# A change to a kernel

A Trainium2 kernel in raw Bass. Each change is traced through the code before it is run; then its result is given, and at the end why.

## The inputs

From the reference program:

~~~python
kernel_name = 'mk_lm_tower_d1_tok_ids1024_r4_fa41df'
~~~

The reference program's inputs, by name, type and shape:

~~~text
x: int32 [16, 256]
L0_tok_emb: float32 [8000, 256]
L0_tok_w_q: float32 [256, 256]
L0_tok_w_k: float32 [256, 256]
L0_tok_w_v: float32 [256, 256]
L0_tok_pos_enc: float32 [512, 256]
L0_attn_ln_w: float32 [256]
L0_attn_ln_b: float32 [256]
L0_attn_in_proj_w: float32 [1288, 256]
L0_attn_conv_w: float32 [768, 4]
L0_attn_conv_b: float32 [768]
L0_attn_dt_bias: float32 [8]
L0_attn_A_log: float32 [8]
L0_attn_D: float32 [8]
L0_attn_norm_w: float32 [512]
L0_attn_out_proj_w: float32 [256, 512]
L0_ffn_w_router: float32 [256, 8]
L0_ffn_w1: float32 [8, 256, 1024]
L0_ffn_w2: float32 [8, 1024, 256]
L0_ffn_bias: float32 [1, 1, 256]
~~~

## The kernel

This version passes the check below. Parts that the changes do not touch are left out, as marked.

~~~python
import concourse.bass as bass
from concourse import mybir
from contextlib import ExitStack
F32 = mybir.dt.float32
F32R = mybir.dt.float32r
BF16 = mybir.dt.bfloat16
I32 = mybir.dt.int32
U32 = mybir.dt.uint32
ALU = mybir.AluOpType
ACT = mybir.ActivationFunctionType
AX = mybir.AxisListType
P = 128
# ... lines 13 to 20 left out
    def __init__(self, sem, steps=1, credit=0):
        self.sem, self.steps, self.credit = sem, steps, credit
    def __getitem__(self, p):
        return self.sem
    def now(self, r, p, step=None):
        step = self.steps if step is None else step
        return r.value(2 * self.steps, self.credit - 2 * self.steps + p * self.steps + step)
    def before(self, r, p):
        assert self.credit == 2 * self.steps
        return r.value(2 * self.steps, (p - 1) * self.steps)
# ... lines 31 to 35 left out
    def now(self, r, p):
        return r.value(self.per_turn, self.credit)
    def before(self, r, p):
        assert self.credit == self.per_turn
        return r.value(self.per_turn, 0)
class Chain:
    def __init__(self, eng, sem, links, r=None, p=0, times=2):
        self.eng, self.sem, self.links, self.count = eng, sem, links, 0
        self.r, self.p, self.times = r, p, times
    def mark(self, ins):
        self.count += 1
        ins.then_inc(self.sem, 1)
        return self.count
    def wait(self, count=None):
        self.eng.wait_ge(self.sem, self.value(self.count if count is None else count))
# ... lines 51 to 69 left out
def lm_block(nc, tokens, emb, w_qT, w_kT, w_v, pos_encT, ln_w, ln_b, in_wT, conv_w, conv_b, dt_bias, A_log,
             D_skip, norm_w, out_wT, w_router, w1, w2, bias, out, slots_dram):
    N_TILES = tokens.shape[1]
    T = N_TILES * P
    VOCAB, DM = emb.shape
    KD = DM // P
    L = 2 * P
    NB = T // L
    PAIRS = NB // 2
    DI = out_wT.shape[0]
    NH = dt_bias.shape[1]
    HD = DI // NH
    KI = DI // P
    NS = P
    CC = DI + 2 * NS
    MC = CC // P
    TAPS = conv_w.shape[2]
    NE = w_router.shape[2]
    FF = w1.shape[1]
    KF = FF // P
    CAP = 2 * T // NE
    NSLOT = NE * CAP
    JS = CAP // P
    GW = 4 * P
    NG = CAP // GW
    ROW = slots_dram.shape[1]
    C_W0, C_E0, C_TOK = DM, DM + 2, DM + 3
    assert (L, KD, MC, NS, TAPS) == (256, 2, 6, 128, 4) and NH * P == 1024 and NE == 8 and HD * NH == 4 * P
    FRONT_LINKS, BACK_LINKS, RESIDUAL_LINKS, ROUTING_LINKS, MOE_LINKS, N_EARLY, N_SMALL = 29, 4, 4, 14, 3, 2, 10
    with ExitStack() as ctx:
        def sb(name, shape, dt=F32, c=ctx):
            return c.enter_context(nc.sbuf_tensor(name, shape, dt))
        def sem(name):
            return ctx.enter_context(nc.semaphore(name))
# ... lines 104 to 106 left out
            return DmaSignal([sem(f"{name}{p}") for p in range(2)], per_turn, credit)
# ... lines 108 to 113 stand in the diff
        staged = w_raw[:, :, :].rearrange("p w n -> p (w n)")
        w_in = staged[:, 0:W_IN].rearrange("p (k n) -> p k n", k=KD)
        wqk_in = staged[:, W_IN:W_IN + 2 * KD * DM].rearrange("p (s k n) -> p s k n", s=2, k=KD)
# ... lines 117 to 129 left out
        w_in_hi = fb("w_in_hi", [P, KD, in_wT.shape[1]], F32R)
        w_in_lo = fb("w_in_lo", [P, KD, in_wT.shape[1]], F32R)
        w_dt = fb("w_dt", [P, KD, NH])
        w_out = fb("w_out", [P, KI, DM])
# ... lines 134 to 144 left out
        bias_b = fb("bias_b", [P, DM])
# ... lines 146 to 160 left out
        hT = [t[:, :, :] for t in hn]
# ... lines 162 to 164 left out
        xc = pair("xc", [P, MC, L])
        sz = pair("sz", [P, KD, DI])
        xs = pair("xs", [P, KD, DI])
        xdt = pair("xdt", [P, KD, DI])
        seg_hi, seg = shared(("seg_hi", [P, KD, NH, P], F32R), ("seg", [P, KD, NH, P]))
        seg_lo, y, yT = shared(("seg_lo", [P, KD, NH, P], F32R), ("y", [P, KD, DI]), ("yT", [P, KD, KI, P]))
# ... lines 171 to 174 left out
        h2 = pair("h2", [P, KD, DM])
        hb = pair("hb", [P, KD, DM])
        rows = pair("rows", [P, KD, ROW])
        v2T = pair("v2T", [P, KD, L])
# ... lines 179 to 184 left out
        dt_ = pair("dt_", [P, KD, NH]); a_ = pair("a_", [P, KD, NH])
        a_hi = pair("a_hi", [P, KD, NH], F32R); a_lo = pair("a_lo", [P, KD, NH], F32R)
        ea = pair("ea", [P, NH]); edec = pair("edec", [P, NH])
        ss = pair("ss", [P, KD]); msq = pair("msq", [P, KD]); rms = pair("rms", [P, KD])
# ... lines 189 to 198 left out
        eb = lambda name, shape, dt=F32: sb(name, shape, dt, second)
        w_hi = [eb(f"w_hi{q}", [P, 2, KD * FF], F32R) for q in range(2)]
        w_lo = [eb(f"w_lo{q}", [P, 2, KD * FF], F32R) for q in range(2)]
        xe = [eb(f"xe{q}", [P, JS, ROW]) for q in range(2)]
        xe_hi = [eb(f"xe_hi{g}", [P, KD, GW], F32R) for g in range(2)]
        xe_lo = [eb(f"xe_lo{g}", [P, KD, GW], F32R) for g in range(2)]
# ... lines 205 to 208 left out
        base = eb("base", [P, JS, DM])
        e_now = eb("e_now", [P, 1])
        is_first = [eb(f"is_first{q}", [P, JS]) for q in range(2)]
        wd = [eb(f"wd{q}", [P, JS]) for q in range(2)]
        w_slot = [eb(f"w_slot{q}", [P, JS]) for q in range(2)]
        tok_slot = [eb(f"tok_slot{q}", [P, JS], I32) for q in range(2)]
        second.close()
        bank = [[ctx.enter_context(nc.psum_tensor(f"bank{p}{i}", [P, 512], F32)) for i in range(4)]
                for p in range(2)]
        s_qk = sem("s_qk")
        s_early = sem("s_early")
        s_small = sem("s_small")
        s_win = [sem(f"s_win{k}") for k in range(KD)]
# ... lines 222 to 228 stand in the diff
        s_below = sem("s_below")
# ... lines 230 to 236 left out
        s_dump = sem("s_dump")
# ... lines 238 to 252 left out
        xs_psum = signal("xs_psum", 2); xs_ready = signal("xs_ready", 2); xdt_ready = signal("xdt_ready", 2)
# ... lines 254 to 258 left out
        y_ready = signal("y_ready", 2); ss_ready = signal("ss_ready")
# ... lines 260 to 264 left out
        hb_stored = dma_signal("hb_stored", 16, 16)
# ... lines 266 to 276 left out
        w1_split = sem("w1_split")
# ... lines 278 to 283 stand in the diff
        xe_split = sem("xe_split")
# ... lines 285 to 290 left out
        added = sem("added")
# ... lines 292 to 300 left out
        def bc(ap, shape):
            return ap.to_broadcast(shape)
        GROUPS = (2, 0, 1)
# ... lines 304 to 312 stand in the diff
        y_bank = bank[1][2:4]
        block = ctx.enter_context(nc.Block(no_gpsimd_drain=True))
        @block.sync
        def _(sp):
            sp.dma_start(tok_all[:, 0:N_TILES], tokens).then_inc(s_tok, 16)
            sp.dma_start(wqk_in[:, 0, :, :], w_qT.rearrange("(k p) n -> p k n", p=P)).then_inc(s_qk, 16)
            sp.dma_start(wqk_in[:, 1, :, :], w_kT.rearrange("(k p) n -> p k n", p=P)).then_inc(s_qk, 16)
            sp.dma_start(posT[:, :, :], pos_encT).then_inc(s_early, 16)
            sp.dma_start(wv[:, :, :], w_v.rearrange("(k p) n -> p k n", p=P)).then_inc(s_early, 16)
            sp.wait_ge(gathered[0], gathered.per_turn)
# ... lines 323 to 331 left out
            for dst, src in small:
                sp.dma_start(dst, src).then_inc(s_small, 16)
            sp.wait_ge(s_template, 1)
            for loaded in s_win:
                sp.wait_ge(loaded, 16)
            sp.wait_ge(s_wout, 16)
# ... lines 338 to 345 stand in the diff
                         w1[0:DM, :].rearrange("(k p) f -> p k f", p=P)).then_inc(w_loaded, 16)
            sp.dma_start(w_raw[:, 1, :].rearrange("p (k f) -> p k f", k=KF),
                         w2[0:FF, :].rearrange("(k p) f -> p k f", p=P)).then_inc(w_loaded, 16)
            with sp.Fori(1, PAIRS + 1) as reg:
                r = Turn(reg)
                for p in range(2):
                    sp.wait_ge(hb_ready[p], hb_ready.now(r, p))
                    sp.dma_start(out[bass.ds(r.value(2 * L, p * L - 2 * L), L), :]
                                 .rearrange("(k p) n -> p k n", p=P), hb[p][:, :, :]).then_inc(hb_stored[p], 16)
# ... lines 355 to 378 left out
            with sp.Fori(1, NE // 2) as r:
                for q in range(2):
# ... lines 381 to 383 left out
                    sp.wait_ge(slot_info, e)
                    load_slots(e + 1, q)
            load_weights(NE - 1)
            sp.wait_ge(added, 16 * NE * JS)
            sp.wait_ge(expert_added, 2 + NE)
        @block.gpsimd
        def _(pool):
            g = nc.gpsimd
            g.memset(zero_row[:, :], 0.0)
# ... lines 393 to 398 stand in the diff
            pool.wait_ge(s_mask0, 1)
            g.affine_select(out=ident[:, :], in_=ident[:, :], compare_op=ALU.not_equal, fill=1.0, base=0,
                            pattern=[[-1, P]], channel_multiplier=1)
            g.affine_select(out=tri[:, :], in_=tri[:, :], compare_op=ALU.is_ge, fill=0.0, base=0,
                            pattern=[[1, P]], channel_multiplier=-1)
            g.affine_select(out=below[:, :], in_=below[:, :], compare_op=ALU.is_gt, fill=0.0, base=0,
                            pattern=[[-1, P]], channel_multiplier=1)
            g.affine_select(out=before_b[:, :], in_=before_b[:, :], compare_op=ALU.is_gt, fill=0.0, base=0,
                            pattern=[[1, P]], channel_multiplier=-1)
            g.iota(e_iota[:, :], pattern=[[1, NE]], base=0, channel_multiplier=0,
                   allow_small_or_imprecise_dtypes=True)
            g.iota(tok_iota[:, :], pattern=[[P, KD]], base=0, channel_multiplier=1).then_inc(s_masks, 1)
            g.iota(zero_row[:, C_TOK:C_TOK + 1].bitcast(I32), pattern=[[0, 1]], base=T,
                   channel_multiplier=1).then_inc(s_template, 1)
# ... lines 413 to 425 left out
            for p in range(2):
                pool.sem_inc(hb_stored[p], hb_stored.credit)
# ... lines 428 to 430 left out
            for k in range(KD):
# ... lines 432 to 440 stand in the diff
                g.tensor_tensor(w_out[:, :, :], w_out[:, :, :], bc(nw[:, :].unsqueeze(2), [P, KI, DM]), ALU.mult)\
# ... lines 442 to 481 left out
            def with_bias(r, p):
                pool.wait_ge(hb_stored[p], hb_stored.before(r, p))
                pool.wait_ge(h2_ready[p], h2_ready.now(r, p))
                g.tensor_tensor(hb[p][:, :, :], h2[p][:, :, :], bc(bias_b[:, :].unsqueeze(1), [P, KD, DM]),
                                ALU.add).then_inc(hb_ready[p], 1)
            def describe_rows(t, p):
                hold(pool, tok_next[p], tok_next.now(t, p, 0))
                hold(pool, ohs_ready[p], ohs_ready.now(t, p))
                g.tensor_copy(rows[p][:, :, C_TOK].bitcast(I32), tok_iota[:, :])
                g.tensor_copy(rows[p][:, :, C_E0], topf[p][:, :, 0])
                g.tensor_tensor(rows[p][:, :, C_W0:C_W0 + 2], top[p][:, :, 0:2],
                                bc(linv[p][:, :].unsqueeze(2), [P, KD, 2]), ALU.mult).then_inc(row_info[p], 1)
                g.tensor_tensor(tok_iota[:, :], tok_iota[:, :], tok_step[:, :], ALU.add).then_inc(tok_next[p], 1)
# ... lines 495 to 504 left out
            def free_rows(t, p):
                pool.wait_ge(scattered[p], scattered.now(t, p))
                pool.sem_inc(rows_free[p], 1)
            def half(p, f, b, t, nf, final=False):
                q = 1 - p
                if not f:
                    if b:
# ... lines 512 to 514 left out
                        pool.wait_ge(y_ready[q], y_ready.now(b, q))
                        with_bias(Turn(b.reg, b.shift - 1), q)
# ... lines 517 to 533 stand in the diff
                if not final:
# ... lines 535 to 570 left out
            def fetch_sums():
                for j in range(JS):
                    g.indirect_dma_start(base[:, j, :], None, out,
                                         bass.IndirectOffsetOnAxis(ap=tok_slot[1][:, j:j + 1], axis=0))\
                        .then_inc(fetched[j * 2 // JS], 16)
                for part in fetched:
                    pool.wait_ge(part, 16 * (JS // 2))
            def write_sums():
                pool.wait_ge(summed_up, 1)
                for j in range(JS):
                    if j >= JS // 2:
# ... lines 582 to 588 stand in the diff
                if last:
                    pool.wait_ge(slot_info, NE)
# ... lines 591 to 596 left out
        def _(act):
            sc = nc.scalar
# ... lines 599 to 601 left out
            def copy(dst, src, signal_, func=ACT.Copy, **kw):
                sc.activation(dst, src, func, **kw).then_inc(signal_, 1)
# ... lines 604 to 671 left out
            def decay(r, p, i):
                act.wait_ge(seg_psum[p], seg_psum.now(r, p, i + 1))
                c, half_ = i // 2, i % 2
                copy(seg[p][:, c, 4 * half_:4 * half_ + 4, :].rearrange("p h l -> p (h l)"),
                     bank[p][SEG_BANK[i]][:, :], decay_ready[p], ACT.Exp)
# ... lines 677 to 693 stand in the diff
            def transposed_rows(t, p):
                act.wait_ge(v2T_psum[p], v2T_psum.now(t, p))
                copy(flat(v2T[p][:, :, :]), bank[p][2][:, :], v2T_ready[p])
# ... lines 697 to 699 left out
            def half(p, f, b, t, nf, final=False):
                q = 1 - p
                if b and not f:
# ... lines 703 to 708 left out
                    x_rows(b, q, 0)
# ... lines 710 to 723 stand in the diff
                    return
# ... lines 725 to 772 left out
                    last_tap(f, p, 2)
# ... lines 774 to 779 stand in the diff
                if m == 0:
                    act.wait_ge(w_loaded, n * 32)
                    act.wait_ge(y_psum, n * JS)
# ... lines 783 to 785 left out
            def experts(r, last):
                for g in range(2 * NG):
# ... lines 788 to 797 left out
                    if last and g == 2 * NG - 2:
                        for j in (2, 3):
                            act.wait_ge(ye_ready, 2 + JS * (NE - 1) + j)
                            act.wait_ge(y_psum, Y0 + JS * (NE - 1) + j + 1)
                            sc.activation(ye[1][:, j, :], y_bank[j % 2][:, 0:DM], ACT.Copy,
# ... lines 803 to 808 stand in the diff
            vc = nc.vector
            def flat(t):
                return t.rearrange("p a b -> p (a b)")
            def heads(t):
                return t.rearrange("p (h d) -> p h d", h=NH)
# ... lines 814 to 816 left out
            prep.wait()
# ... lines 818 to 825 left out
            def embedded(r, p):
                dve.wait_ge(xT_psum[p], xT_psum.now(r, p))
                vc.scalar_tensor_tensor(out=flat(xT[p][:, :, :]), in0=bank[p][3][:, :], scalar=float(DM) ** 0.5,
# ... lines 829 to 837 stand in the diff
                routing = Chain(dve, routing_chain, ROUTING_LINKS, t, p)
                def norm_stats(ch, p, src, st6, mean_var):
                    for c in range(KD):
                        last = ch.mark(vc.bn_stats(st6[:, c, :], src[:, c, :]))
                    hold(dve, ch.sem, ch.value(last))
                    for c in range(KD):
                        last = ch.mark(vc.bn_aggr(mean_var[:, c, :], st6[:, c, :]))
                    ch.wait()
# ... lines 846 to 927 left out
                def segment_inputs(r, p, part, a_part):
# ... lines 929 to 932 left out
                    if part is seg_lo:
                        ins.then_inc(seg_in[p], 1)
                def mask_scores(r, p, where):
# ... lines 936 to 941 stand in the diff
                                     bc(dt_[p][:, c, :].unsqueeze(2), [P, NH, HD]), ALU.mult).then_inc(xdt_ready[p], 1)
                def decay_scores(r, p, c):
                    dve.wait_ge(decay_ready[p], decay_ready.now(r, p, 2 * c + 2))
                    dve.wait_ge(edec_ready[p], edec_ready.now(r, p))
                    dve.wait_ge(gm_ready[p], gm_ready.now(r, p))
                    vc.tensor_tensor(seg[p][:, c, :, :], seg[p][:, c, :, :], bc(gm[p][:, c, :].unsqueeze(1), [P, NH, P]),
                                     ALU.mult).then_inc(m_ready[c][p], 1)
# ... lines 949 to 961 left out
                def second_y(r, p):
                    back.wait(carried_y.last)
                    dve.wait_ge(skip_ready[p], skip_ready.now(r, p, 2))
                    back.mark(vc.tensor_tensor(y[p][:, 1, :], y[p][:, 1, :], xs[p][:, 1, :], ALU.add))
                    back.wait()
                    dve.wait_ge(yd_psum[p], yd_psum.now(r, p))
                    own = back.mark(vc.tensor_tensor(y[p][:, 1, :], bank[p][YD_BANK[1]][:, :], y[p][:, 1, :], ALU.add))
                    gated(r, p, 1, own)
                def mean_square(r, p):
# ... lines 971 to 982 stand in the diff
                def residual_norm(r, p):
                    own = Chain(dve, residual_chain, RESIDUAL_LINKS, r, p)
                    hold(dve, h2_ready[p], h2_ready.now(r, p))
                    norm_stats(own, p, h2[p], stats2[p], mv2[p])
# ... lines 987 to 994 stand in the diff
                    logits = bank[p][3][:, 0:KD * NE].rearrange("p (c e) -> p c e", c=KD)
                    routing.mark(vc.tensor_reduce(lmax[p][:, :], logits, AX.X, ALU.max, negate=True))
                    routing.wait()
# ... lines 998 to 1018 left out
                def slots_of(t, p):
# ... lines 1020 to 1027 left out
                    routing.wait(summed)
# ... lines 1029 to 1031 left out
                    routing.wait(kept)
                    placed = routing.mark(vc.scalar_tensor_tensor(out=sl[p][:, :], in0=sl[p][:, :],
                                                                  scalar=-float(NSLOT), in1=valid[p][:, :],
# ... lines 1035 to 1040 stand in the diff
                        routing.wait()
                q = 1 - p
                if b and not f:
                    mask_scores(b, q, p)
# ... lines 1045 to 1060 stand in the diff
                    count_choices(p)
                    back.close()
# ... lines 1063 to 1075 left out
                if f and not b:
                    dve.wait_ge(s_small, 16 * N_SMALL)
                    dve.wait_ge(s_nega, 1)
                    prep.mark(vc.tensor_scalar(neg_a[:, :], neg_a[:, :], -1.0, None, ALU.mult))
                    prep.wait()
                if t:
# ... lines 1082 to 1091 stand in the diff
                    split_hT(f, p)
                if b:
                    second_y(b, q)
                if f:
# ... lines 1096 to 1101 stand in the diff
                    conv(f, p, 0)
                if t:
# ... lines 1104 to 1106 left out
                if b:
                    mean_square(b, q)
# ... lines 1109 to 1115 stand in the diff
                    back.close()
                if t:
# ... lines 1118 to 1120 left out
            dve.sem_inc(xe_split, 1)
# ... lines 1122 to 1134 left out
            def experts(r, last):
                def slot_infos(e, q):
                    ch = Chain(dve, moe_chain_sem, MOE_LINKS, e, q)
# ... lines 1138 to 1142 left out
                    ch.wait()
                    ch.mark(vc.tensor_tensor(wd[q][:, :], wd[q][:, :], is_first[q][:, :], ALU.mult))
                    ch.wait()
                    vc.tensor_tensor(w_slot[q][:, :], wd[q][:, :], xe[q][:, :, C_W0 + 1], ALU.add)
                    vc.tensor_scalar(e_now[:, :], e_now[:, :], 1.0, None, ALU.add)
                    ch.mark(vc.tensor_copy(tok_slot[q][:, :], xe[q][:, :, C_TOK].bitcast(I32)))
                    hold(dve, ch.sem, ch.value(ch.count))
                    dve.sem_inc(slot_info, 1)
                    ch.close()
                def split_x(g):
                    dve.wait_ge(xeT_psum, r * (2 * NG) + (g + 1 - 2 * NG))
                    for k in range(KD):
                        vc.tensor_copy(xe_hi[g % 2][:, k, :], x_bank[k][:, :]).then_inc(x_half, 1)
                    for k in range(KD):
                        dve.wait_ge(x_half, r * (2 * NG * KD) + (g * KD + k + 1 - 2 * NG * KD))
                        ins = vc.tensor_tensor(xe_lo[g % 2][:, k, :], x_bank[k][:, :], xe_hi[g % 2][:, k, :].bitcast(F32),
                                               ALU.subtract)
                    ins.then_inc(xe_split, 1)
# ... lines 1161 to 1166 left out
                def weigh(g):
                    q, half = g // NG, g % NG
                    for n in range(2 if last and g == 2 * NG - 2 else 4):
# ... lines 1170 to 1172 left out
                        if last and g == 2 * NG - 1 and n == 0:
                            dve.wait_ge(fetched[1], 16 * (JS // 2))
                        dve.wait_ge(y_psum, r * (2 * JS) + (Y0 + 4 * g + n + 1 - 2 * JS))
# ... lines 1176 to 1179 left out
                        else:
                            ins = vc.tensor_scalar(ye[q][:, j, :], y_bank[n % 2][:, 0:DM], w_slot[q][:, j:j + 1], None,
# ... lines 1182 to 1188 stand in the diff
                for g in range(2 * NG):
# ... lines 1190 to 1193 left out
                    if last and g == 2 * NG - 2:
                        dve.wait_ge(fetched[0], 16 * (JS // 2))
                        dve.wait_ge(ye_ready, 2 + JS * (NE - 1) + JS // 2)
# ... lines 1197 to 1205 left out
        def _(pe):
            te = nc.tensor
            def keep_clock(spare, times):
                for _ in range(times):
                    te.matmul(bank[spare][1][:, 0:P], ident[:, :], ident[:, :], start=True, stop=True)
# ... lines 1211 to 1218 left out
            def transposes(p, b, srcs):
                for n, src in enumerate(srcs):
                    ins = te.transpose(bank[p][b][:, n * P:(n + 1) * P], src, ident[:, :])
                return ins
# ... lines 1223 to 1226 left out
            def half(p, f, b, t, nf, final=False):
# ... lines 1228 to 1247 left out
                def attend(r, p):
# ... lines 1249 to 1259 left out
                def project(p, dst, transposed, k, tokens_, columns, first_, last_):
# ... lines 1261 to 1263 left out
                    for n, (h_, w_) in enumerate(pairs_):
                        ins = te.matmul(dst, *((w_, h_) if transposed else (h_, w_)), start=first_ and n == 0,
# ... lines 1266 to 1273 stand in the diff
                            ins = te.matmul(bank[p][1][:, c * NH:(c + 1) * NH], hT[p][:, k, c * P:(c + 1) * P],
# ... lines 1275 to 1308 left out
                def segment_sums(r, p, i):
# ... lines 1310 to 1317 left out
                    if i == 3:
                        pe.wait_ge(xs_ready[p], xs_ready.now(r, p, 1))
                        pe.wait_ge(xdt_ready[p], xdt_ready.now(r, p, 1))
                    for part in (seg_hi, seg_lo):
                        ins = te.matmul(bank[p][SEG_BANK[i]][:, :], below_r[:, :],
# ... lines 1323 to 1335 stand in the diff
                    pe.wait_ge(bs_ready[p], bs_ready.now(r, p))
                    pe.wait_ge(xdec_ready[p], xdec_ready.now(r, p))
                    te.matmul(bank[p][3][:, :], bs[p][:, :], xdec[p][:, :], start=True, stop=True)\
                        .then_inc(state_psum[p], 1)
# ... lines 1340 to 1346 stand in the diff
                                        xdt[p][:, c, h * HD:(h + 1) * HD], start=True, stop=True)
                    ins.then_inc(yd_psum[p], 1)
# ... lines 1349 to 1353 left out
                def to_yT(r, p, c):
# ... lines 1355 to 1372 stand in the diff
                        pe.wait_ge(v_ready[p], v_ready.now(f, p))
                    transposes(p, 2, [rows[p][:, c, k * P:(k + 1) * P] for k in range(KD) for c in range(KD)])\
                        .then_inc(v2T_psum[p], 1)
                def route(t, p):
# ... lines 1377 to 1382 left out
                def choices_before(t, p):
                    pe.wait_ge(ohs_ready[p], ohs_ready.now(t, p))
                    for c in range(KD):
                        dst = bank[p][3][:, CHOICES + c * NE:CHOICES + (c + 1) * NE]
                        te.matmul(dst, before_b[:, :], ohs[p][:, c, :], start=True, stop=False)
                        for cc in range(c):
                            te.matmul(dst, ones_b[:, :], ohs[p][:, cc, :], start=False, stop=False)
                        ins = te.matmul(dst, ones_b[:, :], oh_sum[:, :], start=False, stop=True)
                    ins.then_inc(pos_psum[p], 1)
                q = 1 - p
                if b and not f:
                    project_z(b, q, 0)
                    project_z(b, q, 1)
# ... lines 1396 to 1406 stand in the diff
                    chunk_state(b, q)
                    own_chunk(b, q, 0)
# ... lines 1409 to 1426 stand in the diff
                    choices_before(t, p)
# ... lines 1428 to 1462 left out
                if not b:
                    keep_clock(q, FILL["hT"])
                if f:
# ... lines 1466 to 1475 stand in the diff
                if f:
# ... lines 1477 to 1503 left out
            def experts(r, last):
# ... lines 1505 to 1526 left out
                def second_product(g):
                    q = g // NG
                    pe.wait_ge(w2_split, r * 2 + (q - 1))
                    for j in range(4):
                        pe.wait_ge(ye_ready, r * (2 * JS) + (4 * g + j + 1 - 2 * JS))
# ... lines 1532 to 1538 left out
                        ins.then_inc(y_psum, 1)
# ... lines 1540 to 1552 stand in the diff
                    first_product(g)
# ... lines 1554 to 1558 left out
def kernel(x, L0_tok_emb, L0_tok_w_q, L0_tok_w_k, L0_tok_w_v, L0_tok_pos_enc, L0_attn_ln_w, L0_attn_ln_b,
# ... lines 1560 to 1564 left out
    A = np.asarray
    x = A(x)
    nb, length = x.shape
    tokens = nb * length
    dm = A(L0_tok_emb).shape[1]
    ne, _, ff = A(L0_ffn_w1).shape
# ... lines 1571 to 1589 left out
    arrays, aps = {}, {}
    for name, a in laid_out.items():
        arrays[name] = np.ascontiguousarray(a)
        aps[name] = nc.dram_tensor(name, a.shape, mybir.dt.from_np(a.dtype), kind="ExternalInput").ap()
    aps["out"] = nc.dram_tensor("out", (tokens + P, dm), F32, kind="ExternalOutput").ap()
    aps["slots_dram"] = nc.dram_tensor("slots_dram", (2 * tokens, dm + 4), F32).ap()
    lm_block(nc, **aps)
    r = run_bass_kernel_spmd(nc, [arrays], core_ids=[0])
    return r.results[0]["out"][:tokens].reshape(nb, length, dm)
~~~

## The check

Each version is built for the chip and then run in the instruction-level simulator with its race detector on. The run must end, and the outputs must be finite and agree with the reference within bounds. A version can fail by a data race, a semaphore race, a deadlock, NaN or inf, wrong values, a read of memory that it has not written, or a refusal by the build. The simulator fills memory that was never written with NaN and refuses most reads of bytes that still belong to an earlier tile.

## Change 1, to the kernel above

~~~diff
--- before.py
+++ after.py
@@ -108,6 +108,7 @@
         ident = sb("ident", [P, P])
         w_raw = sb("w_raw", [P, 2, KD * FF])
         zero_row = sb("zero_row", [P, ROW])
+        warm = sb("warm", [P, 1])
         tok_iota = sb("tok_iota", [P, KD], I32)
         tok_step = sb("tok_step", [P, KD], I32)
         W_IN = KD * in_wT.shape[1]
@@ -222,7 +223,6 @@
         s_wout = sem("s_wout")
         w_out_ready = sem("w_out_ready")
         w_in_split = sem("w_in_split")
-        w_in_low0 = sem("w_in_low0")
         s_tok = sem("s_tok")
         hold.counts = {nc.vector.engine: sem("dve_held"), nc.gpsimd.engine: sem("pool_held")}
         s_clamped = sem("s_clamped")
@@ -278,6 +278,8 @@
         w2_split = sem("w2_split")
         xe_loaded = [dma_signal(f"xe{half_}_loaded", 16) for half_ in range(NG)]
         first_rows = sem("first_rows")
+        first_half = sem("first_half")
+        first_high = sem("first_high")
         slot_info = sem("slot_info")
         xeT_psum = sem("xeT_psum")
         x_half = sem("x_half")
@@ -304,9 +306,9 @@
         XBC_BANK, Z_BANK, SEG_BANK = (2, 0, 3), (2, 0), (1, 3, 0, 2)
         CHOICES = KD * NE
         XS_BANK, YD_BANK, YT_BANK = (2, 1), (1, 0), (3, 1)
-        FILL = dict(t=4, scores=4, attend=7, hT=30, dt=12)
-        DRAIN = dict(rows=2, seg0=2, rows1=8, state=6, yT1=5, out=4)
-        LAST = dict(v2T=19, route=2, choices=8)
+        FILL = dict(t=4, scores=4, attend=5, hT=18, dt=8)
+        DRAIN = dict(rows=2, seg0=1, seg2=8, state=2, out=2)
+        LAST = dict(v2T=10, route=2, choices=9)
         PER_TURN = 2 * NG * KF
         h_bank = bank[0]
         x_bank = bank[1][0:2]
@@ -338,8 +340,7 @@
             sp.dma_start(slots_dram.rearrange("(n p) c -> p n c", p=P),
                          zero_row[:, :].unsqueeze(1).to_broadcast([P, NSLOT // P, ROW])).then_inc(s_fill, 16)
             sp.dma_start(out[T:T + P, :], zero_row[:, 0:DM]).then_inc(s_dump, 16)
-            sp.wait_ge(w_in_split, KD + 1)
-            sp.wait_ge(w_in_low0, 1)
+            sp.wait_ge(w_in_split, 2 * KD)
             sp.wait_ge(w_out_ready, 1)
             sp.wait_ge(s_wqk, 1)
             sp.dma_start(w_raw[:, 0, :].rearrange("p (k f) -> p k f", k=KD),
@@ -393,6 +394,7 @@
             for m, val in ((ident, 0.0), (tri, 1.0), (below, 1.0), (before_b, 1.0), (ones_b, 1.0)):
                 g.memset(m[:, :], val)
             g.memset(neg_half[:, :], -0.5)
+            g.memset(warm[:, :], 0.0)
             g.memset(tok_step[:, :], L)
             g.memset(oh_sum[:, :], 0.0)
             g.memset(tok_all[:, N_TILES:], 0).then_inc(s_mask0, 1)
@@ -432,9 +434,11 @@
                 pool.wait_ge(s_win[k], 16)
                 g.tensor_copy(w_in_hi[:, k, :], w_in[:, k, :]).then_inc(w_in_split, 1)
             g.tensor_copy(w_dt[:, :, :], w_in[:, :, DI + CC:])
-            pool.wait_ge(w_in_split, KD)
-            g.tensor_tensor(w_in_lo[:, 1, :], w_in[:, 1, :], w_in_hi[:, 1, :].bitcast(F32), ALU.subtract)\
-                .then_inc(w_in_split, 1)
+            def low_half(k):
+                pool.wait_ge(w_in_split, KD + k)
+                g.tensor_tensor(w_in_lo[:, k, :], w_in[:, k, :], w_in_hi[:, k, :].bitcast(F32), ALU.subtract)\
+                    .then_inc(w_in_split, 1)
+            low_half(0)
             def scale_w_out():
                 pool.wait_ge(s_wout, 16)
                 pool.wait_ge(s_small, 16 * N_SMALL)
@@ -517,17 +521,15 @@
                         second_root(t, p)
                         gated_root(b, q)
                         with_bias(t, p)
-                        describe_rows(t, p)
                         second_root(b, q)
-                        with_bias(b, q)
-                    else:
-                        describe_rows(t, p)
+                    describe_rows(t, p)
                     scatter_rows(t, p)
-                    free_rows(t, p)
                     return
                 if b:
                     decayed_x(b, q)
                 norm_roots(f, p)
+                if not b:
+                    low_half(1)
                 if b:
                     skip_x(b, q, 0)
                     skip_x(b, q, 1)
@@ -582,7 +584,7 @@
                         hold(pool, ye_ready, 2 + JS * (NE - 1) + j + 1)
                     g.indirect_dma_start(out, bass.IndirectOffsetOnAxis(ap=tok_slot[1][:, j:j + 1], axis=0),
                                          ye[1][:, j, :], None).then_inc(added, 16)
-                    pool.wait_ge(added, 16 * (JS * (NE - 1) + j + 1))
+                pool.wait_ge(added, 16 * JS * NE)
                 pool.sem_inc(expert_added, 1)
             def experts(r, last):
                 add_results(r * 2 - 1, 0)
@@ -677,17 +679,24 @@
             def end_decay(r, p):
                 act.wait_ge(decay_ready[p], decay_ready.now(r, p, 2))
                 copy(edec[p][:, :], seg[p][:, 0, :, P - 1], edec_ready[p])
+            def late_rows(r, p):
+                act.wait_ge(xdt_ready[p], xdt_ready.now(r, p))
+                copy(xs[p][:, 1, :], bank[1 - p][2][:, :], xs_ready[p])
             def x_rows(r, p, c):
                 act.wait_ge(xs_psum[p], xs_psum.now(r, p, c + 1))
                 copy(xs[p][:, c, :], bank[p][XS_BANK[c]][:, :], xs_ready[p])
             def state(r, p):
                 act.wait_ge(state_psum[p], state_psum.now(r, p))
                 copy(st[p][:, :], bank[p][3][:, :], st_ready[p])
+            def square(r, p, c):
+                act.wait_ge(y_ready[p], y_ready.now(r, p, c + 1))
+                ins = sc.activation(sz[p][:, c, :], y[p][:, c, :], ACT.Square, accum_out=ss[p][:, c:c + 1])
+                if c == KD - 1:
+                    ins.then_inc(ss_ready[p], 1)
             def squares(r, p):
                 act.wait_ge(y_ready[p], y_ready.now(r, p))
                 for c in range(KD):
-                    ins = sc.activation(sz[p][:, c, :], y[p][:, c, :], ACT.Square, accum_out=ss[p][:, c:c + 1])
-                ins.then_inc(ss_ready[p], 1)
+                    square(r, p, c)
             def transposed_y(r, p, c):
                 act.wait_ge(yT_psum[p], yT_psum.now(r, p, c + 1))
                 copy(flat(yT[p][:, c, :, :]), bank[p][YT_BANK[c]][:, :], yT_ready[p])
@@ -710,14 +719,15 @@
                     decay(b, q, 0)
                     decay(b, q, 1)
                     end_decay(b, q)
-                    x_rows(b, q, 1)
                     carry_exp(b, q)
                     decay(b, q, 2)
                     decay(b, q, 3)
+                    late_rows(b, q)
                     state(b, q)
+                    square(b, q, 0)
                     transposed_y(b, q, 0)
+                    square(b, q, 1)
                     transposed_y(b, q, 1)
-                    squares(b, q)
                     norm_2(t, p)
                     transposed_rows(t, p)
                     router_exp(t, p)
@@ -774,6 +784,7 @@
                 if b:
                     squares(b, q)
             run_batches(sc.Fori, half, PAIRS)
+            sc.activation(warm[:, :], warm[:, :], ACT.Gelu_apprx_tanh)
             act.wait_ge(part_done, 1)
             act.sem_inc(hhi_ready, H_BANKS)
             def high_weights(n, q, m):
@@ -803,6 +814,8 @@
                                           scale=w_slot[1][:, j:j + 1]).then_inc(ye_ready, 1)
             for m in range(CHUNKS):
                 high_weights(1, 0, m)
+            act.wait_ge(xeT_psum, 1)
+            sc.activation(xe_hi[0][:, 1, :], x_bank[1][:, :], ACT.Copy).then_inc(first_high, 1)
             run_experts(sc.Fori, experts)
         @block.vector
         def _(dve):
@@ -829,9 +842,6 @@
                                         in1=flat(posT[:, :, :]), op0=ALU.mult, op1=ALU.add).then_inc(xT_ready[p], 1)
             dve.wait_ge(s_early, 16 * N_EARLY)
             embedded(Turn(1), 0)
-            dve.wait_ge(w_in_split, 1)
-            vc.tensor_tensor(w_in_lo[:, 0, :], w_in[:, 0, :], w_in_hi[:, 0, :].bitcast(F32), ALU.subtract)\
-                .then_inc(w_in_low0, 1)
             def half(p, f, b, t, nf, final=False):
                 front = Chain(dve, front_chain, FRONT_LINKS, f, p)
                 back = Chain(dve, back_chain, BACK_LINKS, b, 1 - p)
@@ -936,6 +946,10 @@
                     dve.wait_ge(bs_ready[p], bs_ready.now(r, p))
                     vc.tensor_tensor(gm[p][:, :, :], bank[where][3][:, P:3 * P].rearrange("p (c l) -> p c l", c=KD),
                                      bc(tri[:, :].unsqueeze(1), [P, KD, P]), ALU.mult).then_inc(gm_ready[p], 1)
+                def times_dt_early(r, p):
+                    dve.wait_ge(xs_psum[p], xs_psum.now(r, p))
+                    vc.tensor_tensor(heads(xdt[p][:, 1, :]), heads(bank[1 - p][2][:, :]),
+                                     bc(dt_[p][:, 1, :].unsqueeze(2), [P, NH, HD]), ALU.mult).then_inc(xdt_ready[p], 1)
                 def times_dt(r, p, c):
                     dve.wait_ge(xs_ready[p], xs_ready.now(r, p, c + 1))
                     vc.tensor_tensor(heads(xdt[p][:, c, :]), heads(bank[p][XS_BANK[c]][:, :]),
@@ -971,12 +985,12 @@
                     dve.wait_ge(ss_ready[p], ss_ready.now(r, p))
                     vc.tensor_scalar(msq[p][:, :], ss[p][:, :], 1.0 / DI, EPS, ALU.mult, ALU.add)\
                         .then_inc(msq_ready[p], 1)
-                def residual_sum(r, p):
+                def residual_sum(r, p, where):
                     dve.wait_ge(out_psum[p], out_psum.now(r, p))
                     dve.wait_ge(rms_ready[p], rms_ready.now(r, p))
                     dve.wait_ge(hu_ready[p], hu_ready.now(r, p))
                     for c in range(KD):
-                        ins = vc.scalar_tensor_tensor(out=h2[p][:, c, :], in0=bank[p][0][:, c * DM:(c + 1) * DM],
+                        ins = vc.scalar_tensor_tensor(out=h2[p][:, c, :], in0=bank[where][0][:, c * DM:(c + 1) * DM],
                                                       scalar=rms[p][:, c:c + 1], in1=hu[p][:, c, :],
                                                       op0=ALU.mult, op1=ALU.add)
                     ins.then_inc(h2_ready[p], 1)
@@ -987,8 +1001,8 @@
                     vc.tensor_scalar(lm2[p][:, :], mv2[p][:, :, 0], -1.0, None, ALU.mult)
                     vc.tensor_scalar(lv2[p][:, :], mv2[p][:, :, 1], EPS, None, ALU.add).then_inc(lv2_ready[p], 1)
                     own.close()
-                def residual(r, p):
-                    residual_sum(r, p)
+                def residual(r, p, where):
+                    residual_sum(r, p, where)
                     residual_norm(r, p)
                 def router_in(t, p):
                     dve.wait_ge(logit_psum[p], logit_psum.now(t, p))
@@ -1035,6 +1049,10 @@
                                                                   op0=ALU.add, op1=ALU.mult))
                     routing.wait(placed)
                     vc.tensor_scalar(slot[p][:, :], sl[p][:, :], float(NSLOT), None, ALU.add).then_inc(slot_ready[p], 1)
+                def with_bias(r, p):
+                    dve.wait_ge(hb_stored[p], hb_stored.before(r, p))
+                    vc.tensor_tensor(hb[p][:, :, :], h2[p][:, :, :], bc(bias_b[:, :].unsqueeze(1), [P, KD, DM]),
+                                     ALU.add).then_inc(hb_ready[p], 1)
                 def count_choices(p):
                     for c in range(KD):
                         routing.mark(vc.tensor_tensor(oh_sum[:, :], oh_sum[:, :], ohs[p][:, c, :], ALU.add))
@@ -1045,16 +1063,16 @@
                     segment_inputs(b, q, seg_hi, a_hi)
                     times_dt(b, q, 0)
                     segment_inputs(b, q, seg_lo, a_lo)
+                    times_dt_early(b, q)
                     decay_scores(b, q, 0)
-                    times_dt(b, q, 1)
                     decay_scores(b, q, 1)
-                    residual_sum(t, p)
+                    residual_sum(t, p, p)
                     first_y(b, q)
                     carried_y(b, q)
                     second_y(b, q)
                     residual_norm(t, p)
                     mean_square(b, q)
-                    residual(b, q)
+                    residual(b, q, p)
                     router_in(t, p)
                     router_top(t, p)
                     slots_of(t, p)
@@ -1082,10 +1100,11 @@
                     router_in(t, p)
                 if b:
                     times_dt(b, q, 1)
+                if b:
+                    decay_scores(b, q, 1)
                 if t:
                     router_top(t, p)
                 if b:
-                    decay_scores(b, q, 1)
                     first_y(b, q)
                     carried_y(b, q)
                 if f:
@@ -1096,6 +1115,8 @@
                     dt_in(f, p)
                 if t:
                     slots_of(t, p)
+                if not f:
+                    with_bias(t, p)
                 if nf:
                     embedded(nf, q)
                 if f:
@@ -1109,7 +1130,7 @@
                 if f:
                     conv(f, p, 2)
                 if b and nf:
-                    residual(b, q)
+                    residual(b, q, q)
                 if f:
                     front.close()
                 if b:
@@ -1182,7 +1203,14 @@
                                                    ALU.mult)
                         ins.then_inc(ye_ready, 1)
                 if last is None:
-                    split_x(0)
+                    dve.wait_ge(first_half, 1)
+                    vc.tensor_copy(xe_hi[0][:, 0, :], x_bank[0][:, :]).then_inc(x_half, 1)
+                    dve.wait_ge(x_half, 1)
+                    vc.tensor_tensor(xe_lo[0][:, 0, :], x_bank[0][:, :], xe_hi[0][:, 0, :].bitcast(F32), ALU.subtract)\
+                        .then_inc(x_half, 1)
+                    dve.wait_ge(first_high, 1)
+                    vc.tensor_tensor(xe_lo[0][:, 1, :], x_bank[1][:, :], xe_hi[0][:, 1, :].bitcast(F32), ALU.subtract)\
+                        .then_inc(xe_split, 1)
                     slot_infos(Turn(1), 0)
                     low_weights(1, 0, 1, w2_split)
                     return
@@ -1266,8 +1294,7 @@
                                         stop=last_ and n == 2)
                     return ins
                 def project_dt(r, p):
-                    pe.wait_ge(w_in_split, KD + 1)
-                    pe.wait_ge(w_in_low0, 1)
+                    pe.wait_ge(w_in_split, 2 * KD)
                     pe.wait_ge(hT_ready[p], hT_ready.now(r, p))
                     for c in range(KD):
                         for k in range(KD):
@@ -1323,13 +1350,13 @@
                                         part[p][:, c, 4 * half:4 * half + 4, :].rearrange("p h l -> p (h l)"),
                                         start=part is seg_hi, stop=part is seg_lo)
                     ins.then_inc(seg_psum[p], 1)
-                def x_to_rows(r, p, c):
+                def x_to_rows(r, p, c, where=None):
                     if c == 0:
                         pe.wait_ge(sz_ready[p], sz_ready.now(r, p, 1))
                         pe.wait_ge(xc_ready[p], xc_ready.now(r, p))
-                    else:
+                    elif where is None:
                         pe.wait_ge(decay_ready[p], decay_ready.now(r, p, 1))
-                    transposes(p, XS_BANK[c], [xc[p][:, m, c * P:(c + 1) * P] for m in range(KI)])\
+                    transposes(p if where is None else where, XS_BANK[c] if where is None else 2, [xc[p][:, m, c * P:(c + 1) * P] for m in range(KI)])\
                         .then_inc(xs_psum[p], 1)
                 def chunk_state(r, p):
                     pe.wait_ge(decay_ready[p], decay_ready.now(r, p, 2))
@@ -1340,7 +1367,8 @@
                 def own_chunk(r, p, c):
                     pe.wait_ge(m_ready[c][p], m_ready[c].now(r, p))
                     if c == 0:
-                        pe.wait_ge(xs_ready[p], xs_ready.now(r, p, 2))
+                        if f:
+                            pe.wait_ge(xs_ready[p], xs_ready.now(r, p, 2))
                         pe.wait_ge(xdt_ready[p], xdt_ready.now(r, p, 2))
                     for h in range(NH):
                         ins = te.matmul(bank[p][YD_BANK[c]][:, h * HD:(h + 1) * HD], seg[p][:, c, h, :],
@@ -1355,18 +1383,18 @@
                     pe.wait_ge(y_ready[p], y_ready.now(r, p, c + 1))
                     transposes(p, YT_BANK[c], [y[p][:, c, k * P:(k + 1) * P] for k in range(KI)])\
                         .then_inc(yT_psum[p], 1)
-                def project_rows(r, p, c):
+                def project_rows(r, p, c, where):
                     pe.wait_ge(w_out_ready, 1)
                     pe.wait_ge(yT_ready[p], yT_ready.now(r, p, c + 1))
                     for k in range(KI):
-                        ins = te.matmul(bank[p][0][:, c * DM:(c + 1) * DM], yT[p][:, c, k, :], w_out[:, k, :],
+                        ins = te.matmul(bank[where][0][:, c * DM:(c + 1) * DM], yT[p][:, c, k, :], w_out[:, k, :],
                                         start=(k == 0), stop=(k == KI - 1))
                     if c == KD - 1:
                         ins.then_inc(out_psum[p], 1)
                 def project_out(r, p):
                     pe.wait_ge(yT_ready[p], yT_ready.now(r, p))
                     for c in range(KD):
-                        project_rows(r, p, c)
+                        project_rows(r, p, c, p)
                 def to_v2T(t, p):
                     pe.wait_ge(v2_ready[p], v2_ready.now(t, p))
                     if f:
@@ -1396,11 +1424,11 @@
                     state_inputs(b, q, p)
                     keep_clock(p, DRAIN["rows"])
                     x_to_rows(b, q, 0)
+                    x_to_rows(b, q, 1, p)
                     keep_clock(p, DRAIN["seg0"])
                     segment_sums(b, q, 0)
                     segment_sums(b, q, 1)
-                    keep_clock(p, DRAIN["rows1"])
-                    x_to_rows(b, q, 1)
+                    keep_clock(p, DRAIN["seg2"])
                     segment_sums(b, q, 2)
                     segment_sums(b, q, 3)
                     keep_clock(p, DRAIN["state"])
@@ -1409,18 +1437,18 @@
                     from_state(b, q)
                     own_chunk(b, q, 1)
                     to_yT(b, q, 0)
-                    pe.wait_ge(y_ready[q], y_ready.now(b, q))
-                    project_rows(b, q, 0)
+                    pe.wait_ge(h2_ready[p], h2_ready.now(t, p))
+                    project_rows(b, q, 0, p)
                     to_yT(b, q, 1)
                     keep_clock(p, DRAIN["out"])
-                    project_rows(b, q, 1)
+                    project_rows(b, q, 1, p)
                     to_v2T(t, p)
                     route(t, p)
-                    choices_before(t, p)
                     return
                 if not f:
                     keep_clock(p, LAST["v2T"])
                     to_v2T(t, p)
+                    choices_before(t, q)
                     keep_clock(p, LAST["route"])
                     route(t, p)
                     keep_clock(p, LAST["choices"])
@@ -1466,10 +1494,11 @@
                     to_hT(f, p)
                 if b:
                     from_state(b, q)
+                if b:
+                    own_chunk(b, q, 1)
                 if t:
                     choices_before(t, p)
                 if b:
-                    own_chunk(b, q, 1)
                     to_yT(b, q, 0)
                 if not b:
                     keep_clock(q, FILL["dt"])
@@ -1540,13 +1569,13 @@
                 if last is None:
                     pe.wait_ge(xe_split, 1)
                     pe.wait_ge(first_rows, 16)
-                    for j in range(4):
-                        if j == 2:
-                            pe.wait_ge(xe_loaded[0][0], 16)
-                        for k in range(KD):
+                    for k, signal_ in ((0, first_half), (1, xeT_psum)):
+                        for j in range(4):
+                            if k == 0 and j == 2:
+                                pe.wait_ge(xe_loaded[0][0], 16)
                             ins = te.transpose(x_bank[k][:, j * P:(j + 1) * P], xe[0][:, j, k * P:(k + 1) * P],
                                                ident[:, :])
-                    ins.then_inc(xeT_psum, 1)
+                        ins.then_inc(signal_, 1)
                     keep_clock(0, 6)
                     return
                 for g in range(2 * NG):
~~~

### Trace

1. The hunks in order:
- New tile `warm`; `w_in_low0` dropped; `first_half` and `first_high` added; filler counts changed.
- SP and `project_dt` now wait `w_in_split` at 2*KD.
- Pool memsets `warm`; `low_half(k)` writes `w_in_lo`; the last halves lose `with_bias(b, q)` and `free_rows`; `low_half(1)` follows `norm_roots`; `write_sums` waits once on `added`.
- ACT gains `late_rows`, `square`, a Gelu on `warm`, and a copy into `xe_hi[0][:, 1, :]`.
- DVE loses its `w_in_lo` write, gains `times_dt_early` and `with_bias`; residuals take `where`; `decay_scores(b, q, 1)` moves up; the first expert split is done by halves.
- PE: `x_to_rows` to `bank[p][2]`, `project_rows` to `bank[p][0]`, an `xs_ready` wait only under `f`, `choices_before(t, q)` in the last half, `own_chunk(b, q, 1)` earlier, first transposes ordered by k.

2. `w_in_split`, KD = 2. The two high copies give 2. `low_half(0)` waits for 2 and gives 3. `low_half(1)` waits for 3 and gives 4. The call under `if not b` lies after the `not f` return, so it runs only in the first front half. PE waits for 4 before the dt product; Pool's `norm_roots` precedes `low_half(1)` and needs DVE statistics, not PE's dt. The `w_dt` copy precedes both low halves on Pool, so 4 also covers its read of the staging. No cycle, one incrementer.

3. `warm`: could the Gelu read it unwritten? Pool writes it before the memset that raises `s_mask0`. The masks wait on that, and PE transposes with `ident`, whose results ACT consumes long before its line. Written and ordered.

4. Drain half, p = 0, q = 1. `x_to_rows(b, q, 1, p)` writes bank[0][2]. Previous users there include x rows 0, segment 3 and, last, the `from_state` product of batch 0, which `carried_y` reads. `to_yT` 1 of that batch waited `y_ready` at 2, which DVE raises after `carried_y`, so the bank is free. `times_dt_early` waits `xs_psum` at 2 and reads it. `late_rows` waits `xdt_ready` at 2 and reads it afterwards, so DVE and ACT do not collide.

5. Does `to_v2T(t, 0)`, which writes bank[0][2] later, overtake the `late_rows` read, now that the `xs_ready` wait is under `if f`? Pool's `skip_x` for chunk 1 needs the xs row, `second_y` waits `skip_ready` at 2, and `to_yT(b, q, 1)` waits `y_ready` at 2. Also `transposed_y` sits behind `late_rows` on ACT, a strict FIFO by the Trainium skill's TensorE page, and PE waits `yT_ready`. Ordered both ways.

6. Other banks of batch 1. Segment 3 uses bank[1][2] after `xs_ready` and `xdt_ready` at 1, so x rows 0 have been read. `own_chunk` 0 uses bank[1][1] after `m_ready[0]`, hence after decay 0; chunk 1 uses bank[1][0] after `m_ready[1]`, hence after decay 2. The state bank 3 waits `decay_ready` at 2. No overlap.

7. `project_rows(b, q, 0, p)` writes bank[0][0], which holds the output of batch 0 until `residual_sum(t, p, p)`. The new `h2_ready[p]` wait covers that read. DVE reaches `residual_sum` after `decay_scores`, which need neither `project_rows` nor anything after it. `residual(b, q, p)` reads the same bank 0 after `out_psum[1]`. The removed `y_ready` wait guarded bank[1][0], no longer the target.

8. Squares: `square` 0 waits `y_ready` 1 and `square` 1 waits 2; PE's chunk-0 transposed copy on ACT lies between. `to_yT(1)` waits only `y_ready` 2 in DVE's hands. `ss_ready` still rises once. `sz` chunk c is overwritten after the gated product that reads it signals `y_ready`. No hang.

9. `choices_before(t, q)` in the last half: p = 1, q = 0, the same final turn. It needs `ohs_ready[0]`, from `router_top(t, 0)` in the drain. PE first does `to_v2T(t, 1)`, which needs `v2_ready[1]`; that follows `residual(b, q, p)`, placed before `router_in(t, 0)` on DVE, and Pool's `second_root(b, q)`, placed before `describe_rows`. DVE blocks in `slots_of(t, 0)` only after both inputs exist. `count_choices(p)` comes after that, so `oh_sum` is read unmodified. No cycle.

10. DVE `with_bias(t, p)` in the last half: `h2[1]` was completed and held by `residual_norm`; `bias_b` was covered by `s_small`. `hb_ready` now has two incrementers, but Pool's last `with_bias` precedes `second_root(b, q)`, whose `nm2_ready` leads through ACT and PE to DVE's `router_in(t, p)`, ahead of its `with_bias`. No ambiguous wait.

11. Steady half: DVE `decay_scores(1)` before `router_top`, PE `own_chunk(1)` before `choices_before`. Segment 3 waits `xs_ready` and `xdt_ready` at 1, both earlier. Nothing before `own_chunk` on PE waits for `ohs_ready`. The ACT order there is left out, but its decays follow PE's segment sums, not the router top.

12. Expert prologue. PE raises `first_half` after bank[1][0] and `xeT_psum` to 1 after bank[1][1]. DVE raises `x_half` to 1 with the high copy and 2 with the low subtraction; the next group (g = 1, r = 1) waits for 3 and 4 as before. ACT's high half passes through `first_high` to DVE, then `xe_split`, so PE's product sees both. DVE's read of bank[1][1] follows ACT's.

13. Removed `free_rows`: it held Pool until the scatters had read `rows`. Could a later expert tile overwrite `rows`? The expert tiles overlay the first part, and the increments of `part_done` and SP's waits on `scattered` are left out. The expert rows cannot be loaded from `slots_dram` without those scatters, so a wait is expected there, but the line is not printed.

14. `write_sums`: JS scatters to `out` are now in flight together. Tokens are distinct within one expert. Empty slots carry T + partition, so two column blocks with empties at one partition would name the same dump row. With a capacity equal to the mean load, this needs expert 7 short by more than one block of 128. The dump rows are not returned, so values cannot change; only the race detector could object, depending on drawn loads or on how widely it takes an indirect write. The single wait at 16 * JS * NE is a full count, safe for the semaphore.

15. Nothing certain fails. The riskiest new accesses are the unordered scatters of step 14 and the overlay of step 13; among the printed lines, the bank moves are closed by `h2_ready[p]`, `xdt_ready` and `yT_ready`. The forecast is a pass, with a data race as the chief alternative.

Verdict before the run: it passes the check (chance of passing: 66 in 100).

### Result

The version failed with a data race.

~~~text
RaceCondition: Single-core race (core 0)
WRITE(out) without proper synchronization with prior op WRITE(out) that updates added to 992, but this WRITE only waited on added >= 896. Both are SDMA packets (numbered per (queue, engine) ring, over the whole run, in the order their producers registered them): prior is packet #165 on SWDGE queue 0 (qPoolDynamic) engine 0; current is packet #166 on SWDGE queue 0 (qPoolDynamic) engine 0: same ring (engine 0), but no packet from #165 up to (not including) #166 carries DMB or WB, and a bit on the later packet itself orders nothing before it. Remedy: DMB or WB on the earlier packet (or one betwee [cut]
Prior Instruction I-989 :  PL DMACopy out=[dt.float32@out_set:[[256, 4224], [1, 256]]] in=[dt.float32@ye1_set+1280:[[2048, 128], [1, 256]], dt.int32@tok_slot1_set+5:[[8, 128], [1, 1]], R[Pool_last_index_987]] queue=qPoolDynamic mode=Copy oob_is_err=True cce_op=AluOpType.bypass single_packet=False ant_dge_precooked=False  update:S[added]+=16
Current Instruction I-994 :  PL DMACopy out=[dt.float32@out_set:[[256, 4224], [1, 256]]] in=[dt.float32@ye1_set+1536:[[2048, 128], [1, 256]], dt.int32@tok_slot1_set+6:[[8, 128], [1, 1]], R[Pool_last_index_992]] queue=qPoolDynamic mode=Copy oob_is_err=True cce_op=AluOpType.bypass single_packet=False ant_dge_precooked=False  update:S[added]+=16
~~~

## Trying a fix

Step 14 found this: `write_sums` leaves its scatters unordered. The prior write, column 5 (`ye1_set+1280`), takes `added` to 992; the current one, column 6 (`+1536`), waited only for 896. The wait must follow each scatter inside the loop. The message's remedy is cut.

~~~diff
--- before.py
+++ after.py
@@ -585,5 +585,5 @@
                     g.indirect_dma_start(out, bass.IndirectOffsetOnAxis(ap=tok_slot[1][:, j:j + 1], axis=0),
                                          ye[1][:, j, :], None).then_inc(added, 16)
-                pool.wait_ge(added, 16 * JS * NE)
+                    pool.wait_ge(added, 16 * (JS * (NE - 1) + j + 1))
                 pool.sem_inc(expert_added, 1)
             def experts(r, last):
~~~

Each scatter to `out` is now issued only after the previous one has landed. The last wait, at j = 7, is for 16 * 64 = 1024, the full count that the single wait had, so `expert_added` keeps its order and no new cycle arises. The race lay at the very end of the run, so most of the change had already executed cleanly. What remains is a later check of values or a race that this one hid. Chance of passing: 92 in 100.

The patched version passed the check.

The pass confirms that the order between expert 7's scatters was the only fault the check saw; the patched version was not run on a chip. The patch cures it and gives up the overlap of those eight scatters. "The wait must follow each scatter" is too strong: dump rows of their own for each block would also serve, but they need more rows in `out`. The other hunks were not tested alone.

## Why change 1 failed

Two writes to one row need a completion wait between them, even when one engine and queue carry both; the Trainium skill's DMA page says that this alone does not order them. Before the change the wait after each scatter gave that order.

On a chip the write order is open too, but the code returns only `[:tokens]`, so no returned value changes: only the checker objects.

The trace in hindsight. Step 14 reached the mechanism: eight scatters in flight, and two blocks with empties at one partition sharing a dump row. Step 15 then ranked it too low with "Nothing certain fails". Step 14's condition, "this needs expert 7 short by more than one block of 128", is true; the assumption behind the forecast was that the drawn loads would not meet it. Nothing tested that. `CAP = 2 * T // NE` makes total slots equal total choices, so any expert above 1024 choices leaves empties elsewhere, and no printed line balances the router.

The other escape, that discarded rows cannot change values, is true of the output but is no defence against a race detector. If block j holds slots 128 * j onward, filled in order (the lines that load the slots are left out), an overlap in the dump rows between blocks 5 and 6 means that expert 7 likely filled at most 767 of 1024. Step 13's doubt over `free_rows` did not surface: the patched version restores no such wait and passes.

To carry over. When a change takes the waits out from between indirect scatters, check whether any index, padding included, repeats across them; a shared dump row is a write-write race for the checker even if its contents are thrown away.
